# Layer norms, rotary attention and an expert-choice mixture over eight sequences

A Trainium2 kernel in raw Bass, and a series of changes to it. Each change is traced through the code, then its result is given.

The kernel takes eight sequences through two layer norms, rotary attention with 16 heads, an output projection and eight experts that pick their rows from sorted gate scores. Each engine has its own instruction stream. While PE and ACT work through the 32 cycles of one block's attention, jobs through the PSUM bank `side` prepare the next block and project the previous one, and the first block is prepared beforehand across all eight banks. F32R operands are split into high and low parts, and the expert phase reuses attention buffers through views. Counted semaphores order the engines and DMAs against one another, and a `Tally` such as `dve_a` lets DVE wait for its own marked instructions.

## The inputs

The reference program's inputs, by name, type and shape:

~~~text
L0_attn_x: float32 [8, 1024, 256]
L0_attn_ln_w: float32 [256]
L0_attn_ln_b: float32 [256]
L0_attn_Wq: float32 [256, 256]
L0_attn_bq: float32 [256]
L0_attn_Wk: float32 [256, 256]
L0_attn_bk: float32 [256]
L0_attn_Wv: float32 [256, 256]
L0_attn_bv: float32 [256]
L0_attn_Wo: float32 [256, 256]
L0_attn_bo: float32 [256]
L0_ffn_gate_w: float32 [256, 8]
L0_ffn_Wg: float32 [8, 256, 512]
L0_ffn_Wu: float32 [8, 256, 512]
L0_ffn_Wd: float32 [8, 512, 256]
~~~

## The kernel

This version passes the check below. Parts that the changes do not touch are left out, as marked.

~~~python
from contextlib import ExitStack
import concourse.bass as bass
import numpy as np
from concourse import mybir
ACT = mybir.ActivationFunctionType
ALU = mybir.AluOpType
AX_X = mybir.AxisListType.X
F32 = mybir.dt.float32
F32R = mybir.dt.float32r
BF16 = mybir.dt.bfloat16
U32 = mybir.dt.uint32
P = 128
LN_EPS = 1e-5
NHEAD = 16
NEXPERT = 8
DMA = 16
HPG = 4
KEYS_W = 32
NPART = 2
LANE = 64
LANES = P // LANE
NPAIR = HPG // LANES
RING = 3
PROBS = 3
KEPT = 3
SCORE_LIMIT = 78.0
VALUE_LIMIT = 20.0
class Tally:
    def __init__(self, sem, per):
        self.sem, self.per, self.base, self.count, self.limit = sem, per, 0, 0, per
    def start(self, n, spans=1):
        self.base, self.count, self.limit = n * self.per, 0, spans * self.per
    def mark(self, instruction):
        instruction.then_inc(self.sem, 1)
        self.count += 1
        assert self.count <= self.limit
    def skip(self, eng, n):
        eng.sem_inc(self.sem, n)
        self.count += n
    def settle(self, eng, wait=None):
        if wait:
            wait(eng, self.sem, self.base + self.count)
        else:
            eng.wait_ge(self.sem, self.base + self.count)
    def end(self):
        assert self.count == self.limit, (self.count, self.limit)
def build(nc, x, ln_w, ln_b, wq_t, wk_t, wv_t, wo_t, bq, bk, bv, bo, gate_w, wg, wu, wd,
          cos, sin, ident, row0, heads, out):
    T, D = x.shape
    NB = 8
    S = T // NB
    TT = S // P
    DC = D // P
    HALF = S // 2
    HT = HALF // P
    HD = D // NHEAD
    HR = HD // 2
    NG = NHEAD // HPG
    KT = S // P
    STEPS = NG * 2 * KT
    ROWS = 3 * HD
    SHIFT = ROWS
    FULL = ROWS + NPART
    SCALE = float(HD) ** -0.5
    E = NEXPERT
    CAP = 2 * S // E
    BE = NB * E
    LISTS = 2 * BE
    F = wg.shape[2]
    FC = F // P
    q_dram = nc.dram_tensor("q_parts", (NB, NPART, 2, HR, NHEAD, S), F32).ap()
    k_dram = nc.dram_tensor("k_parts", (NB, NPART, 2, HR, NHEAD, S), F32).ap()
    shift_dram = nc.dram_tensor("shift_parts", (NB, NG, NPART, HPG * KT, P), F32).ap()
    o_dram = nc.dram_tensor("o_sums", (NB, 2, NG, HPG, 2, HD, HALF), F32).ap()
    rec_dram = nc.dram_tensor("den_recs", (NB, 2, NHEAD, HALF), F32).ap()
    xn_dram = nc.dram_tensor("xn_rows", (T, D), F32).ap()
    outer = ExitStack()
    with outer:
        def sem(name):
            return outer.enter_context(nc.semaphore(name))
        def keep(name, shape, dt):
            return outer.enter_context(nc.sbuf_tensor(name, shape, dt))
        ident_sb = keep("ident_sb", [P, P], F32)
        row0_sb = keep("row0_sb", [LISTS, 1], F32)
        affinity = keep("affinity", [P, HT, 2, BE], F32)
        top_gate = keep("top_gate", [LISTS, CAP], F32)
        top_row = keep("top_row", [LISTS, CAP], U32)
        with ExitStack() as inner:
            program(nc, inner, locals())
def program(nc, ctx, g):
    (T, D, NB, S, TT, DC, HALF, HT, HD, HR, NG, KT, STEPS, ROWS, SHIFT, FULL, SCALE, E, CAP, BE, LISTS, F, FC) = (
        g[k] for k in "T D NB S TT DC HALF HT HD HR NG KT STEPS ROWS SHIFT FULL SCALE E CAP BE LISTS F FC".split())
    wg, wu, wd = (g[k] for k in "wg wu wd".split())
    SLOTS = 4 * P
    ST = SLOTS // P
    HALVES = CAP // P
    UNITS = NB * HALVES // ST
    COLS = NB * HALVES
    GATE, UP, DOWN = range(3)
    WEIGHTS = 3
# ... lines 101 to 104 left out
    def sb(name, shape, dt=F32):
        return ctx.enter_context(nc.sbuf_tensor(name, shape, dt))
    def ps(name, shape):
        return ctx.enter_context(nc.psum_tensor(name, shape, F32))
    def sem(name):
        return ctx.enter_context(nc.semaphore(name))
    w_hi = [sb(f"w_hi{i}", [P, DC, D], F32R) for i in range(4)]
    w_lo = [sb(f"w_lo{i}", [P, DC, D], F32R) for i in range(4)]
    WQ, WK, WV, WO = range(4)
# ... lines 114 to 117 left out
    bv_sb, bo_sb = sb("bv_sb", [P, D]), sb("bo_sb", [P, D])
    minus_half = sb("minus_half", [P, HT])
    heads_sb, heads_bf = sb("heads_sb", [P, KEYS_W]), sb("heads_bf", [P, KEYS_W], BF16)
    peaks = sb("peaks", [P, 4])
    norms = sb("norms", [1, P])
    terms = sb("terms", [1, KEYS_W + 2 * P + 1])
    bound = sb("bound", [1, NB])
    xin, xn, z = (sb(n, [P, HT, D]) for n in ("xin", "xn", "z"))
    stats = sb("stats", [P, HT, 6])
    mv1, mv2 = sb("mv1", [P, HT, 2]), sb("mv2", [P, HT, 2])
    ve1, ve2 = sb("ve1", [P, HT]), sb("ve2", [P, HT])
    rstd1, rstd2 = sb("rstd1", [P, HT]), sb("rstd2", [P, HT])
    grown, offset = sb("grown", [P, KEPT, TT]), sb("offset", [P, KEPT, TT])
    xnT = sb("xnT", [P, DC, HALF])
    znT = sb("znT", [P, DC, HALF])
    zn_hi, zn_lo = sb("zn_hi", [P, DC, S], F32R), sb("zn_lo", [P, DC, S], F32R)
    lg_max, lg_sum, lg_rec = (sb(n, [P, HT]) for n in ("lg_max", "lg_sum", "lg_rec"))
    lg, lg_exp = sb("lg", [P, HT, E]), sb("lg_exp", [P, HT, E])
    qk = sb("qk", [P, 4, HALF])
    rot = sb("rot", [P, 4, HALF])
    square = [sb(f"square{i}", [P, HALF], BF16) for i in range(4)]
    parts = [sb(f"parts{i}", [P, NPART, 2, HALF], F32R) for i in range(2)]
    v_sb = sb("v_sb", [P, KT, D])
    q_stack = [sb(f"q_stack{i}", [P, NPAIR, S], F32R) for i in range(2)]
    k_stack = [sb(f"k_stack{i}", [P, NPAIR, S], F32R) for i in range(2)]
    v_ones = [sb(f"v_ones{i}", [P, KT, HPG, KEYS_W]) for i in range(2)]
    probs = [sb(f"probs{i}", [P, HPG, HALF]) for i in range(PROBS)]
    row_max = sb("row_max", [P, HPG * KT])
    neg_max = sb("neg_max", [HPG * KT, P])
    shift = sb("shift", [HPG * KT, NPART, P], F32R)
    o_sb = [sb(f"o_sb{i}", [P, HALF]) for i in range(2)]
    num, rec = sb("num", [P, DC, HALF]), sb("rec", [P, DC, HALF])
    den, den_rec = sb("den", [P, NHEAD * HALF // P]), sb("den_rec", [P, NHEAD * HALF // P])
    at_hi = [sb(f"at_hi{i}", [P, DC, 2 * P], F32R) for i in range(2)]
    at_lo = [sb(f"at_lo{i}", [P, DC, 2 * P], F32R) for i in range(2)]
    base = sb("base", [P, TT, D])
    top_scores = znT[0:LISTS, 0, :]
    late_x, late_xn = (probs[1][:, i:i + 2, :].rearrange("p i (t n) -> p (i t) n", n=D) for i in (0, 2))
    late_z = probs[2][:, 0:2, :].rearrange("p i (t n) -> p (i t) n", n=D)
    score = [ps(f"score{i}", [P, 2, HALF]) for i in range(RING)]
    o_ps = ps("o_ps", [P, HALF])
    side = ps("side", [P, HALF])
    def wide(half):
        return half.rearrange("p (c n) -> p c n", c=DC)
    def tall(half):
        return half.rearrange("p (f n) -> p f n", f=FC)
    row_f, gate_f = rot[:, 0, 0:CAP], rot[:, 0, CAP:2 * CAP]
    first_rows, first_wins = (rot[:, 1, i * P:(i + 1) * P].rearrange("p (h n) -> p h n", h=HALVES) for i in range(2))
    gates_flat, rows_flat = rot[:, 1, 2 * P:3 * P], rot[:, 1, 3 * P:4 * P].bitcast(U32)
    gates_all, rows_all = (v.rearrange("p (e b h) -> p e b h", e=E, b=NB) for v in (gates_flat, rows_flat))
    rows_now = [rot[:, 2, i * ST:(i + 1) * ST].bitcast(U32) for i in range(UNITS)]
    w_raw = [xin[:, :, :].rearrange("p (c a) n -> p c (a n)", c=DC),
             xn[:, :, :].rearrange("p (c a) n -> p c (a n)", c=DC), z[:, :, :]]
    low_part = parts[0][:, :, :, :].rearrange("p k a n -> p k (a n)")
    we_hi = [[wide(zn_hi[:, 0, :]), wide(zn_hi[:, 1, :]), tall(zn_lo[:, 0, :])],
             [wide(q_stack[0][:, 0, :]), wide(q_stack[0][:, 1, :]), tall(q_stack[1][:, 0, :])]]
    we_lo = [[wide(zn_lo[:, 1, :]), wide(low_part[:, 0, :]), tall(low_part[:, 1, :])],
             [wide(q_stack[1][:, 1, :]), wide(k_stack[0][:, 0, :]), tall(k_stack[0][:, 1, :])]]
    xs = [qk[:, 2 * i:2 * i + 2, :].rearrange("p i (t n) -> p (i t) n", n=D) for i in range(2)]
    x_hi, x_lo = parts[1][:, 0, :, :], parts[1][:, 1, :, :]
    silu, h = [probs[1][:, i, :] for i in range(2)], [probs[1][:, 2 + i, :] for i in range(2)]
    h_hi = k_stack[1][:, :, :].rearrange("p i (a n) -> p (i a) n", n=SLOTS)
    h_lo = [w[:, :, :].rearrange("p c n -> p (c n)") for w in (w_hi[WQ], w_hi[WK], w_hi[WV], w_lo[WQ])]
    y = [[probs[2][:, 2 * i + t // 2, t % 2 * D:(t % 2 + 1) * D] for t in range(ST)] for i in range(2)]
    g_ps, u_ps, xt_ps = ([score[i][:, 0, :], score[i][:, 1, :]] for i in range(3))
    d_ps = [o_ps[:, :], side[:, :]]
    def rows_ps(t):
        return (d_ps[0], d_ps[1], g_ps[(FC - 1) % 2], u_ps[(FC - 1) % 2])[t][:, 0:D]
    row_cast, row_added, top_merged, top_spread = (
        sem(n) for n in ("row_cast", "row_added", "top_merged", "top_spread"))
    w_in, w_high, w_split = sem("w_in"), sem("w_high"), sem("w_split")
    rows_set = sem("rows_set")
    gathered = [sem(f"gathered{i}") for i in range(2)]
    scattered = [sem(f"scattered{i}") for i in range(UNITS)]
    xt_full, x_high, x_split = sem("xt_full"), sem("x_high"), sem("x_split")
    gate_full, up_full, silu_done, h_done, h_high, h_split = (
        sem(n) for n in ("gate_full", "up_full", "silu_done", "h_done", "h_high", "h_split"))
    down_full, y_scaled = sem("down_full"), sem("y_scaled")
    const_in, table_in, weights_in = sem("const_in"), sem("table_in"), sem("weights_in")
    ones_set, zeros_set, heads_set, passed = sem("ones_set"), sem("zeros_set"), sem("heads_set"), sem("passed")
    const_set, weights_split, weights_high = sem("const_set"), sem("weights_split"), sem("weights_high")
    x_in, xn_out = sem("x_in"), sem("xn_out")
    stats1_done, stats2_done, rstd1_done, rstd2_done = (
        sem(n) for n in ("stats1_done", "stats2_done", "rstd1_done", "rstd2_done"))
    xn_ready, z_ready = sem("xn_ready"), sem("z_ready")
    side_full, side_free, act_free = sem("side_full"), sem("side_free"), sem("act_free")
    gate_cleared, lg_ready = sem("gate_cleared"), sem("lg_ready")
    zn_high, parts_high, half_turned = sem("zn_high"), sem("parts_high"), sem("half_turned")
    late_x_in, q_ready, early_in = sem("late_x_in"), sem("q_ready"), sem("early_in")
    late_in = [sem(n) for n in ("late_q_in", "late_k_in")]
    part_out = [sem(n) for n in ("q_part_out", "k_part_out")]
    qk_copied, first_x_in = sem("qk_copied"), sem("first_x_in")
    zn_ready, lg_exped, aff_done = sem("zn_ready"), sem("lg_exped"), sem("aff_done")
    parts_ready, parts_out = sem("parts_ready"), sem("parts_out")
    v_ones_ready = sem("v_ones_ready")
    stack_in = [sem(f"stack_in{i}") for i in range(2)]
# ... lines 214 to 229 left out
    HPC = P // HD
    QUARTERS = S // (2 * P)
    CONSTS, TABLES = 9, 4
    CYCLES, PAIRS = STEPS // 2, STEPS * NPAIR
    GROUP_PAIRS = PAIRS // NG
    EXTRA_STEP = 51
    assert EXTRA_STEP % 3 == 0 and (STEPS - 1 - EXTRA_STEP) % 3 == 0 and (PAIRS - 2) % RING == 0
    FIRST_JOBS = (("x", 0, 0), ("x", 0, 1), ("z", 0, 0), ("z", 0, 1), ("logits", 0), ("qk", 0, 0), ("qk", 0, 1),
# ... lines 238 to 240 left out
    NEXT_JOBS = {2: ("x", 0, 0), 3: ("x", 0, 1), 4: ("z", 0, 0), 5: ("z", 0, 1), 6: ("logits", 0),
# ... lines 242 to 245 left out
    SECOND_JOBS = {c + (c < 9): job for c, job in NEXT_JOBS.items()}
    PREV_JOBS = {9: ("wo", 0), 15: ("wo", 1), 23: ("wo", 2), 30: ("wo", 3)}
    LAST_JOBS = {0: ("top",), 9: ("wo", 0), 15: ("wo", 1), 23: ("wo", 2), 27: ("lists",), 30: ("wo", 3)}
    END_JOBS = (("wo", 0), ("wo", 1), ("wo", 2), ("wo", 3))
    NFIRST, NNEXT = len(FIRST_JOBS), len(NEXT_JOBS) + len(PREV_JOBS)
    class Jobs:
        def __init__(self, base, by_cycle, order=None):
            self.base, self.by_cycle = base, by_cycle
            order = order or [by_cycle[c] for c in sorted(by_cycle)]
            self.offset = {job: i for i, job in enumerate(order)}
        def before(self, job):
            return self.base + self.offset[job]
        def done(self, job):
            return self.base + (self.offset[job] + 1)
# ... lines 260 to 268 left out
    def by_act(job):
        return job[0] in ("x", "z", "qk")
# ... lines 271 to 275 left out
    NACT = sum(by_act(job) for job in FIRST_JOBS)
    last_jobs = jobs_of(NB - 1)
    end_jobs = Jobs(last_jobs.base + len(LAST_JOBS), None, END_JOBS)
    def jobs_drained(n, job):
        return (first_jobs if n == 0 else jobs_of(n - 1)).drained(job)
    def first_raw(th, k):
        return qk[:, k, :] if th == 0 else (rec, num)[k // 2][:, k % 2, :]
    FIRST_BANKS = tuple(score[i][:, w, :] for i in range(RING) for w in range(2)) + (o_ps[:, :], side[:, :])
    WEIGHT_CYCLE = (20, 21, 22)
    LISTS_CYCLE = 25
    LOW_CYCLE = (28, 29, 30)
    END_BANKS = {("wo", q): (q // 2, q % 2) for q in range(QUARTERS)}
    ROUTER_CYCLE = (9, 19)
    SPLIT_CYCLE = (7, 8, 17, 18)
    LIMIT = (SCORE_LIMIT / SCALE) ** 2
    LIMIT_BITS = int(np.float32(LIMIT).view(np.int32))
    PARTS_DMA = 2 * DMA
    STACK_DMA = 4 * LANES * DMA
    SHIFT_DMA = LANES * DMA
    O_DMA = (HPG + 1) * DMA
    TOP_OPS = 3 * CAP // 8
    TOP_PACE = 4
    def ring_of(p):
        return p % RING if p < PAIRS - 2 else p - (PAIRS - 2)
    def pairs_since(p):
        return next(n for n in range(1, PAIRS) if ring_of((p - n) % PAIRS) == ring_of(p))
# ... lines 302 to 317 left out
    def passes_on(eng, *counts):
        for s, n in counts:
            eng.sem_inc(s, n)
    block = ctx.enter_context(nc.Block())
    @block.sync
    def _(sp):
# ... lines 324 to 334 left out
        assert len(consts) == CONSTS and len(tables) == TABLES
        sp.dma_start(xin[:, :, :], x[0:HALF, :].rearrange("(t p) n -> p t n", p=P)).then_inc(first_x_in, DMA)
        sp.wait_ge(gate_cleared, 1)
        for to, of in consts:
# ... lines 339 to 361 left out
        def store_part(n, th, src):
            dram, landed = (q_dram, k_dram)[src], part_out[src] if n == 0 else parts_out
            sp.dma_start(dram[n, :, :, :, :, th * HALF:(th + 1) * HALF].rearrange("p a i h n -> (i h) (p a) n"),
                         parts[src][:, :, :, :].bitcast(F32).rearrange("k p a n -> k (p a) n")).then_inc(landed, DMA)
        def store_parts(n, th):
            hold(sp, parts_ready, 2 * n + th + 1)
# ... lines 368 to 399 left out
        def load_base(d):
            hold(sp, y_out, 2 * DMA * d)
            rows = x[bass.ds(d * S, S), :].rearrange("(t p) n -> p t n", p=P)
            sp.dma_start(base[:, :, :], rows).then_inc(base_in, DMA)
        def spread_rec(d, qh):
            hold(sp, den_done, 2 * d + qh + 1)
# ... lines 406 to 422 left out
        def attend(b, nxt, prev):
            wide = scores_wide(sp, b)
            jobs = jobs_of(b)
            shift_rows(b, 0, wide)
            if prev is not None:
                store_o(prev, 2 * NG - 1)
                load_den(prev, 1)
            hold(sp, exp_done, b * PAIRS)
            load_stack(b, 1)
            if prev is not None:
                load_base(prev)
            store_o(b, 0)
            hold(sp, exp_done, b * PAIRS + GROUP_PAIRS)
            shift_rows(b, 1, wide)
            if prev is not None:
                load_num(prev, 1)
                spread_rec(prev, 1)
            load_stack(b, 2)
            store_o(b, 1)
            store_o(b, 2)
            if nxt is not None:
                store_parts(nxt, 0)
            else:
                sp.wait_ge(xn_out, 2 * DMA * NB)
                sp.wait_ge(side_free, jobs.base)
                load_weights(0)
            hold(sp, exp_done, b * PAIRS + 2 * GROUP_PAIRS)
            shift_rows(b, 2, wide)
            load_stack(b, 3)
            if prev is not None:
                store_y(prev, 0, jobs)
            store_o(b, 3)
            store_o(b, 4)
            hold(sp, exp_done, b * PAIRS + 3 * GROUP_PAIRS)
            shift_rows(b, 3, wide)
            store_o(b, 5)
            if nxt is not None:
                store_parts(nxt, 1)
                first_stack(nxt)
            store_o(b, 6)
            load_den(b, 0)
            load_num(b, 0)
            spread_rec(b, 0)
            if prev is not None:
                store_y(prev, 1, jobs)
# ... lines 468 to 498 left out
    def _(pool):
        pool.memset(gate_sb[:, :, :], 0.0).then_inc(gate_cleared, 1)
        pool.dma_start(late_x, x[HALF:S, :].rearrange("(t p) n -> p t n", p=P)).then_inc(late_x_in, DMA)
        pool.memset(minus_half[:, :], -0.5).then_inc(const_set, 1)
        pool.memset(k_stack[1][:, :, :].bitcast(F32), 1.0).then_inc(ones_set, 1)
        def load_x(n, th):
            hold(pool, xn_ready, 2 * n + th)
            pool.dma_start(xin[:, :, :], x[bass.ds(n * S + th * HALF, HALF), :]
                           .rearrange("(t p) n -> p t n", p=P)).then_inc(x_in, DMA)
        def deviations(n, th):
            u = 2 * n + th
# ... lines 510 to 550 left out
        def attend(b, nxt, prev):
            if nxt is not None:
                deviations(nxt, 0)
                load_x(nxt, 1)
                store_xn(nxt, 0)
            set_v(b, 1)
            if nxt is not None:
                deviations(nxt, 1)
                store_xn(nxt, 1)
            set_v(b, 2)
            if nxt is not None:
                squares(nxt, 0)
            set_v(b, 3)
            if nxt is not None:
                squares(nxt, 1)
                if nxt + 1 < NB:
                    load_x(nxt + 1, 0)
                hold(pool, side_free, jobs_of(b).done(("v", KT // 2 - 1)))
                set_v(nxt, 0)
# ... lines 570 to 574 left out
        for i in range(2):
            pool.memset(v_ones[i][:, :, :, :], 1.0).then_inc(const_set, 1)
        store_xn(0, 1)
        load_x(1, 0)
# ... lines 579 to 585 left out
        pool.wait_ge(xn_out, 2 * DMA * NB)
        pool.wait_ge(parts_ready, 2 * NB)
        pool.wait_ge(top_spread, 2)
        pool.wait_ge(side_free, last_jobs.done(("lists",)))
# ... lines 590 to 598 left out
    def _(act):
# ... lines 600 to 602 left out
        def high_weights(e, m):
            act.wait_ge(w_in, WEIGHTS * DMA * (e + 1))
            act.copy(we_hi[e % 2][m], w_raw[m]).then_inc(w_high, 1)
        def turned(unit):
            for c in range(DC):
                act.wait_ge(xt_full, DC * unit + c + 1)
                act.copy(x_hi[:, c, :], xt_ps[c]).then_inc(x_high, 1)
        def high(unit, f):
            act.wait_ge(h_done, FC * unit + f + 1)
            act.copy(h_hi[:, f, :], h[f % 2]).then_inc(h_high, 1)
        def expert_unit(unit):
            e, bp = unit // UNITS, unit % UNITS
            for f in range(FC):
                act.wait_ge(gate_full, FC * unit + f + 1)
                act.activation(silu[f % 2], g_ps[f % 2], ACT.Silu).then_inc(silu_done, 1)
                if f > 0:
                    high(unit, f - 1)
            high(unit, FC - 1)
            if unit + 1 < E * UNITS:
                turned(unit + 1)
            if bp < WEIGHTS and e + 1 < E:
                high_weights(e + 1, bp)
        def attend(b, nxt, prev):
            for s in range(STEPS):
                at = b * STEPS + s
                need(act, pv_done, at - steps_since(s) + 1)
                for i in range(NPAIR):
                    p = NPAIR * s + i
                    act.wait_ge(qk_done, b * PAIRS + p + 1)
                    act.activation(probs[probs_of(s)][:, 2 * i:2 * i + 2, :], score[ring_of(p)][:, :, :], ACT.Exp,
                                   scale=SCALE).then_inc(exp_done, 1)
                for th in range(2):
                    if nxt is not None and s == 2 * ROUTER_CYCLE[th] + 1:
                        router(nxt, th)
                for m in range(WEIGHTS):
                    if nxt is None and s == 2 * WEIGHT_CYCLE[m] + 1:
                        act.wait_ge(side_free, last_jobs.base)
                        high_weights(0, m)
        def first_high(th, s):
            if th == 1:
                act.wait_ge(part_out[s], DMA)
            act.wait_ge((half_turned, rotated)[s], th + 1)
            act.copy(parts[s][:, 0, :, :], qk[:, 2 * s:2 * s + 2, :]).then_inc(parts_high, 1)
        def first_turned(bank, job):
            kind, th, c = job
            if kind == "x":
                act.copy(xnT[:, c, :], bank).then_inc(act_free, 1)
            else:
# ... lines 651 to 654 left out
                if c == DC - 1:
                    act.wait_ge(*first_jobs.drained(job))
                    act.copy(zn_hi[:, :, th * HALF:(th + 1) * HALF], znT[:, :, :]).then_inc(zn_high, 1)
        def first_qk(bank, th, k):
            bias = (bq_sb, bk_sb)[k // 2][:, k % 2:k % 2 + 1]
# ... lines 660 to 696 left out
    def _(pe):
# ... lines 698 to 835 left out
        def attend(b, nxt, prev):
            wide = scores_wide(pe, b)
            jobs = jobs_of(b)
            for c in range(CYCLES):
                if c % KT == 0:
                    hg = c // KT
                    if b == 0 and hg == 0:
                        pe.wait_ge(early_in, STACK_DMA)
                    else:
                        pe.wait_ge(stack_in[hg % 2], (b * (NG // 2) + hg // 2 + hg % 2) * STACK_DMA)
                    with pe.If(wide):
                        if b == 0 and hg == 0:
                            pe.wait_ge(late_in[1], STACK_DMA // 2)
                            pe.wait_ge(late_in[0], STACK_DMA // 2)
                        maxima(b, hg, b * STEPS + 2 * c)
                    with pe.Else():
                        passes_on(pe, (max_full, HPG * KT), (max_turned, 1))
                scores(b, 2 * c)
                for s in (2 * c - 2, 2 * c - 1):
                    if s >= 0:
                        weigh(b, s)
                    elif prev is not None:
                        weigh(prev, STEPS + s)
                scores(b, 2 * c + 1)
                if c in jobs.by_cycle:
                    job = jobs.by_cycle[c]
                    pe.wait_ge(side_free, jobs.before(job))
                    run_job(jobs, job, nxt, prev, side[:, :])
# ... lines 864 to 902 left out
        def down(unit):
            k = unit // UNITS % 2
            def part(t, fs):
                at = slice(t * P, (t + 1) * P)
                for f in fs:
                    pe.wait_ge(h_split, FC * unit + f + 1)
                    for i, (ht, wt) in enumerate(((h_hi[:, f, at], we_hi), (h_lo[f][:, at], we_hi), (h_hi[:, f, at], we_lo))):
                        last = pe.matmul(rows_ps(t), ht, wt[k][DOWN][:, f, :],
                                         start=i == 0 and f == 0, stop=i == 2 and f == FC - 1)
# ... lines 912 to 922 left out
        for unit in range(E * UNITS):
# ... lines 924 to 928 left out
            if unit == 0:
                pe.wait_ge(o_copied, NB * 2 * NG)
                pe.wait_ge(side_free, end_jobs.base)
            down(unit)
            for job in END_JOBS:
# ... lines 934 to 937 left out
    def _(dve):
        def stats_of(n, src, mv, done):
            for t in range(HT):
                last = dve.bn_stats(stats[:, t, :], src[:, t, :])
            dve_n.mark(last)
            dve_n.settle(dve, hold)
            for t in range(HT):
                last = dve.bn_aggr(mv[:, t, :], stats[:, t, :])
            last.then_inc(done, 1)
        def scaled(to, src, mv, rstd, ready=None):
            for t in range(HT):
                last = dve.tensor_scalar(to[:, t, :], src[:, t, :], mv[:, t, 0:1], rstd[:, t:t + 1],
                                         ALU.subtract, ALU.mult)
            last.then_inc(ready, 1)
        def norm1(n, th):
            u = 2 * n + th
            dve_n.start(u)
            if u == 1:
                dve.wait_ge(late_x_in, DMA)
                dve.wait_ge(stats2_done, 1)
            elif u == 0:
                dve.wait_ge(first_x_in, DMA)
            else:
                dve.wait_ge(x_in, DMA * (u - 1))
            stats_of(n, late_x if u == 1 else xin, mv1, stats1_done)
        def norm2(n, th):
            u = 2 * n + th
            dve.wait_ge(rstd1_done, u + 1)
            kept = (slice(None), n % KEPT, slice(th * HT, (th + 1) * HT))
            dve.tensor_scalar(grown[kept], rstd1[:, :], 1.0, None, ALU.add)
            dve.scalar_tensor_tensor(offset[kept], mv1[:, :, 0], -1.0, rstd1[:, :], ALU.mult, ALU.mult)
            if u > 1:
                dve.wait_ge(xn_out, DMA * u)
            to, of = (late_xn, late_x) if u == 1 else (xn, xin)
            scaled(to, of, mv1, rstd1, xn_ready)
            dve.wait_ge(xn_ready, u + 1)
            stats_of(n, to, mv2, stats2_done)
            dve_n.end()
        def norm3(n, th):
            dve.wait_ge(rstd2_done, 2 * n + th + 1)
            if n == 0 and th == 1:
                scaled(late_z, late_xn, mv2, rstd2, z_ready)
            else:
                scaled(z, xn, mv2, rstd2, z_ready)
        def turned_x(bank, th, c):
            dve.tensor_copy(xnT[:, c, :], bank[:, :]).then_inc(side_free, 1)
        def turned_z(bank, n, th, c, drained):
# ... lines 985 to 988 left out
            if c == DC - 1:
                cols = slice(th * HALF, (th + 1) * HALF)
                dve_a.start(2 * n + th)
                dve.wait_ge(*drained)
                dve_a.mark(dve.tensor_copy(zn_hi[:, :, cols], znT[:, :, :]))
                dve_a.settle(dve)
                low_z(th)
        def low_z(th):
            cols = slice(th * HALF, (th + 1) * HALF)
            dve.tensor_tensor(zn_lo[:, :, cols], znT[:, :, :], zn_hi[:, :, cols], ALU.subtract)\
               .then_inc(zn_ready, 1)
        def logits(bank, n, th):
            dve.wait_ge(zn_ready, 2 * n + th + 1)
            turned = znT[:, 0, 0:P]
            dve.transpose(turned, bank[:, 0:P]).then_inc(side_free, 1)
            dve.wait_ge(*jobs_drained(n, ("logits", th)))
            view = turned.rearrange("p (s e) -> p s e", e=KEYS_W)[:, :, 0:E]
            dve_a.mark(dve.tensor_reduce(lg_max[:, :], view, AX_X, ALU.max))
            dve_a.settle(dve)
            dve.tensor_tensor(lg[:, :, :], view, lg_max[:, :].unsqueeze(2).to_broadcast([P, HT, E]),
                              ALU.subtract).then_inc(lg_ready, 1)
        def affinities(n, th):
            u = 2 * n + th
            dve.wait_ge(lg_exped, u + 1)
            dve_a.mark(dve.tensor_reduce(lg_sum[:, :], lg_exp[:, :, :], AX_X, ALU.add))
            dve_a.settle(dve)
            dve_a.mark(dve.reciprocal(lg_rec[:, :], lg_sum[:, :]))
            dve_a.settle(dve)
            for t in range(HT):
                last = dve.tensor_scalar(affinity[:, t, th, bass.ds(n * E, E)], lg_exp[:, t, :],
                                         lg_rec[:, t:t + 1], None, ALU.mult)
            last.then_inc(aff_done, 1)
# ... lines 1021 to 1031 left out
        def first_products(th, s):
            cols = slice(th * HALF, (th + 1) * HALF)
            copied = {(0, 0): 0, (0, 1): 2, (1, 1): 4, (1, 0): 6}[th, s]
            a, b = first_raw(th, 2 * s), first_raw(th, 2 * s + 1)
            dve.wait_ge(qk_copied, copied + 1)
            dve.tensor_tensor(rot[:, 0, :], a, cos_sb[:, cols], ALU.mult)
            dve.tensor_tensor(rot[:, 2, :], a, sin_sb[:, cols], ALU.mult)
            dve.wait_ge(qk_copied, copied + 2)
            dve.tensor_tensor(rot[:, 1, :], b, sin_sb[:, cols], ALU.mult)
            dve_a.mark(dve.tensor_tensor(rot[:, 3, :], b, cos_sb[:, cols], ALU.mult))
        def rotary(s, n=None):
            dve_a.settle(dve)
            dve.tensor_tensor(qk[:, 2 * s, :], rot[:, 0, :], rot[:, 1, :], ALU.subtract)
            last = dve.tensor_tensor(qk[:, 2 * s + 1, :], rot[:, 2, :], rot[:, 3, :], ALU.add)
            if s == 1:
                last.then_inc(rotated, 1)
            elif n == 0:
                last.then_inc(half_turned, 1)
            else:
                dve_a.mark(last)
        def norm_peaks(bank, th):
            dve.tensor_reduce(peaks[0:2 * KEYS_W, th:th + 1], bank[0:2 * KEYS_W, :], AX_X, ALU.max)\
               .then_inc(side_free, 1)
        def value_peak(jobs):
            dve.wait_ge(*jobs.drained(("v", KT // 2 - 1)))
            dve.tensor_reduce(peaks[:, 2:3], v_sb[:, :, :].rearrange("p t d -> p (t d)"), AX_X,
                              ALU.max, apply_absolute_value=True).then_inc(v_peaked, 1)
        def limits(bank, n):
            dve_f.start(n)
            dve_f.mark(dve.tensor_reduce(norms[:, :], bank[0:1, 0:2 * P].rearrange("o (h c) -> o c h", h=2),
                                         AX_X, ALU.max))
            dve.tensor_scalar(terms[:, KEYS_W:KEYS_W + P], bank[0:1, 2 * P:3 * P], LIMIT / VALUE_LIMIT, None, ALU.mult)
            dve.tensor_scalar(terms[:, KEYS_W + P:KEYS_W + 2 * P], bank[0:1, 3 * P:4 * P], -LIMIT / VALUE_LIMIT, None,
# ... lines 1065 to 1068 left out
            to = bound[:, n:n + 1] if isinstance(n, int) else bound[:, bass.ds(n, 1)]
            dve_f.mark(dve.tensor_reduce(to, terms[:, :], AX_X, ALU.max))
            dve_f.settle(dve, hold)
            dve_f.mark(dve.tensor_copy(terms[:, KEYS_W + 2 * P:], to))
# ... lines 1073 to 1075 left out
        def split(n, th, s):
# ... lines 1077 to 1080 left out
            else:
                dve.wait_ge(rotated, u + 1)
            to, of = parts[s], qk[:, 2 * s:2 * s + 2, :]
            dve_a.mark(dve.tensor_copy(to[:, 0, :, :], of))
            dve_a.settle(dve)
            last = dve.tensor_tensor(to[:, 1, :, :], of, to[:, 0, :, :], ALU.subtract)
            if s == 0:
                dve_a.mark(last)
            else:
                last.then_inc(parts_ready, 1)
                dve_a.end()
        def first_low(th, s):
            if (th, s) == (1, 0):
                dve.wait_ge(part_out[0], DMA)
                dve.wait_ge(half_turned, 2)
                dve_a.mark(dve.tensor_copy(parts[0][:, 0, :, :], qk[:, 0:2, :]))
                dve_a.settle(dve)
            else:
                dve.wait_ge(parts_high, th + s + 1)
            dve.tensor_tensor(parts[s][:, 1, :, :], qk[:, 2 * s:2 * s + 2, :], parts[s][:, 0, :, :], ALU.subtract)\
               .then_inc((q_ready, parts_ready)[s], 1)
        def values(bank, n, pair):
            if pair == 0:
                need(dve, v_ones_ready, NG * n)
            for t in range(2):
                last = dve.tensor_tensor(v_sb[:, 2 * pair + t, :], bank[:, t * D:(t + 1) * D], bv_sb[:, :], ALU.add)
            last.then_inc(side_free, 1)
        def widen(d, t):
            dve.scalar_tensor_tensor(base[:, t, :], base[:, t, :], grown[:, d % KEPT, t:t + 1], bo_sb[:, :],
                                     ALU.mult, ALU.add)
        def add_base(bank, d, quarter):
            for i in range(2):
                t = 2 * quarter + i
                last = dve.scalar_tensor_tensor(base[:, t, :], bank[:, i * D:(i + 1) * D],
                                                offset[:, d % KEPT, t:t + 1], base[:, t, :], ALU.add, ALU.add)
            last.then_inc(side_free, 1)
        def affinities_in(bank):
            blocks = P // KEYS_W
            dve.tensor_copy(top_scores.rearrange("l (t s r) -> l t s r", t=blocks, s=HT),
                            bank[0:LISTS, :].rearrange("l (s t r) -> l t s r", s=HT, t=blocks)).then_inc(side_free, 1)
        def order_lists():
            own, other = slice(0, BE), slice(BE, LISTS)
# ... lines 1123 to 1131 left out
        def merge_lists(bank):
# ... lines 1133 to 1138 left out
            dve.tensor_tensor(gates_all.rearrange("p e b h -> p h b e"),
                              first_wins.rearrange("p h (b e) -> p h b e", e=E),
                              gates_of[1].rearrange("p h (b e) -> p h b e", e=E), ALU.max).then_inc(top_spread, 1)
            dve.tensor_tensor(first_wins, first_wins, gates_of[1], ALU.is_ge)
            dve.tensor_tensor(first_rows, first_rows, rows_of[1], ALU.subtract).then_inc(top_merged, 1)
# ... lines 1144 to 1151 left out
        def low_weights(e, m):
            dve.wait_ge(w_high, WEIGHTS * e + m + 1)
            dve.tensor_tensor(we_lo[e % 2][m], w_raw[m], we_hi[e % 2][m], ALU.subtract).then_inc(w_split, 1)
        def turned(unit):
            for c in range(DC):
                dve.wait_ge(x_high, DC * unit + c + 1)
                dve.tensor_tensor(x_lo[:, c, :], xt_ps[c], x_hi[:, c, :], ALU.subtract).then_inc(x_split, 1)
        def low(unit, f):
            dve.wait_ge(h_high, FC * unit + f + 1)
            dve.tensor_tensor(h_lo[f], h[f % 2], h_hi[:, f, :], ALU.subtract).then_inc(h_split, 1)
        def expert_unit(unit):
            e, bp, par = unit // UNITS, unit % UNITS, unit % 2
# ... lines 1164 to 1212 left out
        def copy_o(b, il):
            i = b * 2 * NG + il
            dve.wait_ge(pv_done, (i + 1) * KT)
            need(dve, o_out[il % 2], (b * NG + il // 2) * O_DMA)
            dve.tensor_copy(o_sb[il % 2][:, :], o_ps[:, :]).then_inc(o_copied, 1)
# ... lines 1218 to 1237 left out
        def maxima(b, hg):
            u, n = b * NG + hg, HPG * KT
            dve_b.start(u)
            for k in range(n):
                dve.wait_ge(max_full, u * n + k + 1)
                dve.tensor_reduce(row_max[:, k:k + 1], score[k % 2][:, :, :].rearrange("p a n -> p (a n)"),
                                  AX_X, ALU.max).then_inc(max_free, 1)
            dve.wait_ge(max_turned, u + 1)
            need(dve, shift_out, DMA * u)
# ... lines 1247 to 1265 left out
        def attend(b, nxt, prev):
            wide = scores_wide(dve, b)
            jobs = jobs_of(b)
            for c in range(CYCLES):
                if c % KT == 0:
                    with dve.If(wide):
                        maxima(b, c // KT)
                    with dve.Else():
                        passes_on(dve, (max_free, HPG * KT), (dve_b.sem, dve_b.per), (shift_ready, 1))
                if nxt is not None and c == 0:
                    norm1(nxt, 0)
                    norm2(nxt, 0)
                if c % 4 == 0 and c > 0:
                    copy_o(b, c // 4 - 1)
                elif c == 0 and prev is not None:
                    copy_o(prev, 2 * NG - 1)
                if prev is not None:
                    if c in SPLIT_CYCLE:
                        quarter_split(prev, SPLIT_CYCLE.index(c))
                    if c == 7:
                        invert(prev, 1)
                if nxt is not None:
                    if c == 6:
                        norm1(nxt, 1)
                    elif c == 9:
                        norm2(nxt, 1)
                    elif c in (1, 10):
                        norm3(nxt, c // 10)
                    elif c in (13, 21):
                        affinities(nxt, c // 21)
                    elif c == 28:
                        value_peak(jobs)
                    if c in (11, 21):
                        products(jobs, c // 21, 0)
                    elif c in (12, 22):
                        rotary(0)
                    elif c in (14, 23):
                        products(jobs, c // 23, 1)
                    elif c in (15, 24):
                        rotary(1)
                    if c in (13, 22):
                        split(nxt, c // 22, 0)
                    elif c in (15, 24):
                        split(nxt, c // 24, 1)
                else:
                    for op in range(min(TOP_PACE * max(c - 1, 0), TOP_OPS), min(TOP_PACE * c, TOP_OPS)):
                        take_top(op)
                    if c == LISTS_CYCLE:
                        order_lists()
                if c == 30:
                    invert(b, 0)
                if c in jobs.by_cycle:
                    take(jobs, jobs.by_cycle[c], nxt, prev, side[:, :])
                if nxt is None and c in LOW_CYCLE:
                    if c == LOW_CYCLE[0]:
                        dve.wait_ge(parts_out, NB * 2 * PARTS_DMA)
                    low_weights(0, LOW_CYCLE.index(c))
        dve.memset(peaks[:, :], 0.0).then_inc(zeros_set, 1)
        dve.memset(terms[:, :], 0.0).then_inc(zeros_set, 1)
        dve.memset(k_stack[0][:, :, :].bitcast(F32), 1.0).then_inc(ones_set, 1)
        dve.memset(q_stack[0][:, :, :].bitcast(F32), 0.0).then_inc(ones_set, 1)
        def first(*job):
            take(first_jobs, job, 0, None, FIRST_BANKS[first_jobs.offset[job] % len(FIRST_BANKS)])
        def first_weights(pair):
            dve.wait_ge(weights_high, 2 * pair + 2)
            for i in range(2 * pair, 2 * pair + 2):
                last = dve.tensor_tensor(w_lo[i][:, :, :], raw_weights[i], w_hi[i][:, :, :], ALU.subtract)
            last.then_inc(weights_split, 1)
        def first_low_z(th):
            dve.wait_ge(zn_high, th + 1)
            low_z(th)
        norm1(0, 0)
        norm2(0, 0)
        norm1(0, 1)
        norm3(0, 0)
        first_weights(0)
        norm2(0, 1)
        dve.wait_ge(zeros_set, 2)
        dve_a.start(0, 2)
        first_low_z(0)
        first_weights(1)
        norm3(0, 1)
        dve.wait_ge(const_in, CONSTS * DMA)
        dve.tensor_copy(heads_bf[:, :], heads_sb[:, :]).then_inc(heads_set, 1)
        first("logits", 0)
        dve.wait_ge(table_in, TABLES * DMA)
        first_products(0, 0)
        rotary(0, 0)
        affinities(0, 0)
        first_low_z(1)
        first_low(0, 0)
        dve.wait_ge(half_turned, 1)
        first_products(0, 1)
        rotary(1, 0)
        first("square", 0)
        dve.wait_ge(rotated, 1)
        first_products(1, 1)
        first_low(0, 1)
        dve.wait_ge(parts_ready, 1)
        rotary(1, 0)
        first("v", 0)
        first("v", 1)
        first_low(1, 1)
        first("v", 2)
        first("v", 3)
        value_peak(first_jobs)
        first("square", 1)
        first("logits", 1)
        first("peak")
        dve.wait_ge(act_free, NACT)
        passes_on(dve, (side_free, NACT))
        dve.wait_ge(rotated, 2)
        first_products(1, 0)
        dve.wait_ge(q_ready, 1)
        rotary(0, 0)
        first_low(1, 0)
        affinities(0, 1)
        dve_a.skip(dve, 2 * dve_a.per - dve_a.count)
        dve_a.end()
        attend(0, 1, None)
        for b in range(1, NB - 1):
            attend(b, b + 1, b - 1)
        attend(NB - 1, None, NB - 2)
        copy_o(NB - 1, 2 * NG - 1)
        turned(0)
        for unit in range(E * UNITS):
            expert_unit(unit)
def kernel(**inputs):
    import numpy as np
    import concourse.bacc as bacc
    from concourse.bass_utils import run_bass_kernel_spmd as run
    x = np.ascontiguousarray(inputs["L0_attn_x"])
    NB, S, D = x.shape
    HD = D // NHEAD
    order = np.arange(D).reshape(NHEAD, HD // 2, 2).transpose(2, 1, 0).reshape(D)
    inv_freq = np.float32(1.0) / np.float32(10000.0) ** (np.arange(0, HD, 2, dtype=np.float32) / np.float32(HD))
    angle = np.outer(np.arange(S, dtype=np.float32), inv_freq).astype(np.float32)
    def columns(v):
        return v.reshape(-1, P).T
    arrays = {
# ... lines 1406 to 1420 left out
    args = {k: nc.dram_tensor(f"in_{k}", v.shape, mybir.dt.from_np(v.dtype), kind="ExternalInput").ap()
            for k, v in arrays.items()}
    out = nc.dram_tensor("out_0", (NB * S, D), F32, kind="ExternalOutput").ap()
# ... lines 1424 to 1427 left out
~~~

## The check

Each version is built for the chip and then run in the instruction-level simulator with its race detector on. The run must end, and the outputs must be finite and agree with the reference within bounds. A version can fail by a data race (a PSUM bank conflict among them), a semaphore race, a deadlock, NaN or inf, wrong values, a read of memory that it has not written, or a refusal by the build. The simulator fills memory that was never written with NaN and refuses most reads of bytes that still belong to an earlier tile.

## Change 1, to the kernel above

~~~diff
--- before.py
+++ after.py
@@ -1376,7 +1376,6 @@
         passes_on(dve, (side_free, NACT))
         dve.wait_ge(rotated, 2)
         first_products(1, 0)
-        dve.wait_ge(q_ready, 1)
         rotary(0, 0)
         first_low(1, 0)
         affinities(0, 1)
~~~

The change removes the DVE wait on `q_ready` that stood between `first_products(1, 0)` and the `rotary(0, 0)` of the second half. Two things are to be checked: whether the remaining waits, `dve_a.settle` among them, order the read of `qk[:, 0:2, :]` in `first_low(0, 0)` before `rotary(0, 0)` overwrites it, and whether every other engine's reads of the first half's `qk[:, 0:2, :]` are over by then.

`q_ready` reaches 1 through `first_low(0, 0)`, a DVE subtraction that reads `qk[:, 0:2, :]`. The later `rotary(0, 0)` opens with `dve_a.settle(dve)`. The marks before it are one from `logits` of half 0, one from `first_products(0, 0)`, two from `affinities(0, 0)`, and one each from `first_products(0, 1)`, `first_products(1, 1)`, `logits` of half 1 and `first_products(1, 0)`. The settle therefore awaits 8. The Trainium skill's PSUM page says that VectorE's queue is strict FIFO and that an engine-attached increment fires on completion. The eighth mark sits far behind the subtraction, so a count of 8 means the read is over.

ACT's `first_high(0, 0)` copies the same rows and raises `parts_high`. `first_high(0, 1)` needs `rotated` at 1, which DVE raises only after `first_low(0, 0)`, so the first increment is that of `(0, 0)`. `first_low(0, 0)` waits for it, so ACT's read ends before the subtraction starts. The deleted wait was met by that same DVE instruction and told nothing more about other engines; every order remains.

Verdict: it passes the check.

Result: the version passed the check.

## Change 2, to the kernel above

~~~diff
--- before.py
+++ after.py
@@ -1,3 +1,4 @@
+import itertools
 from contextlib import ExitStack
 import concourse.bass as bass
 import numpy as np
@@ -133,6 +134,9 @@
     zn_hi, zn_lo = sb("zn_hi", [P, DC, S], F32R), sb("zn_lo", [P, DC, S], F32R)
     lg_max, lg_sum, lg_rec = (sb(n, [P, HT]) for n in ("lg_max", "lg_sum", "lg_rec"))
     lg, lg_exp = sb("lg", [P, HT, E]), sb("lg_exp", [P, HT, E])
+    gate_sum = sb("gate_sum", [P, E])
+    moments_of = sb("moments_of", [P, 2, HT])
+    moments = stats[:, 0:2, 0:HT]
     qk = sb("qk", [P, 4, HALF])
     rot = sb("rot", [P, 4, HALF])
     square = [sb(f"square{i}", [P, HALF], BF16) for i in range(4)]
@@ -152,6 +156,7 @@
     at_lo = [sb(f"at_lo{i}", [P, DC, 2 * P], F32R) for i in range(2)]
     base = sb("base", [P, TT, D])
     top_scores = znT[0:LISTS, 0, :]
+    gate_wide = base[:, :, :].rearrange("p t (d e) -> p (t d) e", e=E)
     late_x, late_xn = (probs[1][:, i:i + 2, :].rearrange("p i (t n) -> p (i t) n", n=D) for i in (0, 2))
     late_z = probs[2][:, 0:2, :].rearrange("p i (t n) -> p (i t) n", n=D)
     score = [ps(f"score{i}", [P, 2, HALF]) for i in range(RING)]
@@ -174,9 +179,9 @@
     we_lo = [[wide(zn_lo[:, 1, :]), wide(low_part[:, 0, :]), tall(low_part[:, 1, :])],
              [wide(q_stack[1][:, 1, :]), wide(k_stack[0][:, 0, :]), tall(k_stack[0][:, 1, :])]]
     xs = [qk[:, 2 * i:2 * i + 2, :].rearrange("p i (t n) -> p (i t) n", n=D) for i in range(2)]
-    x_hi, x_lo = parts[1][:, 0, :, :], parts[1][:, 1, :, :]
+    x_hi, x_lo = (k_stack[1][:, i, :].rearrange("p (c n) -> p c n", c=DC) for i in range(2))
     silu, h = [probs[1][:, i, :] for i in range(2)], [probs[1][:, 2 + i, :] for i in range(2)]
-    h_hi = k_stack[1][:, :, :].rearrange("p i (a n) -> p (i a) n", n=SLOTS)
+    h_hi = parts[1][:, :, :, :].rearrange("p k a n -> p (k a) n")
     h_lo = [w[:, :, :].rearrange("p c n -> p (c n)") for w in (w_hi[WQ], w_hi[WK], w_hi[WV], w_lo[WQ])]
     y = [[probs[2][:, 2 * i + t // 2, t % 2 * D:(t % 2 + 1) * D] for t in range(ST)] for i in range(2)]
     g_ps, u_ps, xt_ps = ([score[i][:, 0, :], score[i][:, 1, :]] for i in range(3))
@@ -194,6 +199,9 @@
         sem(n) for n in ("gate_full", "up_full", "silu_done", "h_done", "h_high", "h_split"))
     down_full, y_scaled = sem("down_full"), sem("y_scaled")
     const_in, table_in, weights_in = sem("const_in"), sem("table_in"), sem("weights_in")
+    gate_in, gate_summed = sem("gate_in"), sem("gate_summed")
+    moments_set, moments_turned = sem("moments_set"), sem("moments_turned")
+    moments_used, lg_spread = sem("moments_used"), sem("lg_spread")
     ones_set, zeros_set, heads_set, passed = sem("ones_set"), sem("zeros_set"), sem("heads_set"), sem("passed")
     const_set, weights_split, weights_high = sem("const_set"), sem("weights_split"), sem("weights_high")
     x_in, xn_out = sem("x_in"), sem("xn_out")
~~~

The change moves `x_hi` and `x_lo` onto `k_stack[1]` and `h_hi` onto `parts[1]`, and adds an import, two buffers, two views and six semaphores. Two things are to be checked: whether all earlier users of `k_stack[1]` and `parts[1]` have finished before the expert phase writes the moved views, and whether the added buffers and semaphores fit beside those already allocated.

Both homes hold 2,048 F32R per partition. The views keep their shapes, [P, 2, 512] twice and [P, 4, 512], and `we_hi` and `we_lo` touch neither buffer, so the views trade places. PE last reads `k_stack[1]` in block 7's group 3. On DVE, `copy_o(NB - 1, 2 * NG - 1)` waits for `pv_done` at 64 * 8 = 512, the final weighing, before `turned(0)` writes `x_lo`. ACT's `turned(0)` stands in program order behind block 7's `attend` loop, whose last exponential waits for `qk_done` at 8 * 128 = 1,024, every score. `parts[1]` is written later than before: `high(0, 0)` follows `turned(0)` in ACT's strict FIFO.

`gate_sum` and `moments_of` take 32 bytes each; `moments` and `gate_wide` are views. The printed buffers sum to 203,992 bytes, `cos_sb` and `sin_sb` over S columns to 8,192. With 64 more that is 212,248 of about 212,800, leaving about 550 for the small buffers in the lines left out, such as `gate_sb`, `bq_sb` and `bk_sb`. The 68 printed semaphores become 74 of the core's 256, beside those defined in the lines left out, such as `pv_done`.

Verdict: it passes the check.

Result: the version passed the check.

## Change 3, to the kernel above

~~~diff
--- before.py
+++ after.py
@@ -1096,7 +1096,7 @@
                 dve_a.mark(dve.tensor_copy(parts[0][:, 0, :, :], qk[:, 0:2, :]))
                 dve_a.settle(dve)
             else:
-                dve.wait_ge(parts_high, th + s + 1)
+                dve.wait_ge(parts_high, 2 * th + s + 1)
             dve.tensor_tensor(parts[s][:, 1, :, :], qk[:, 2 * s:2 * s + 2, :], parts[s][:, 0, :, :], ALU.subtract)\
                .then_inc((q_ready, parts_ready)[s], 1)
         def values(bank, n, pair):
~~~

The change makes `first_low` wait for `parts_high` at `2 * th + s + 1` in place of `th + s + 1`, which alters the count only for `first_low(1, 1)`. Two things are to be checked: whether the increments of `parts_high` reach the new count without depending on later DVE work, and whether that count implies that the second half's copy into `parts[1][:, 0, :, :]` is complete.

`first_low(1, 0)` takes the `if` branch and makes its own copy on DVE, so the formula serves three calls: 1, 2 and, for `first_low(1, 1)`, 2 + 1 + 1 = 4 where 3 stood. ACT raises `parts_high` by one in each `first_high(th, s)`, after waiting for `(half_turned, rotated)[s]` at `th + 1`. When DVE comes to `first_low(1, 1)` it has issued one `rotary(0, 0)` and two `rotary(1, 0)`, so `half_turned` stops at 1 and `rotated` at 2. That admits the copies for (0, 0), (0, 1) and (1, 1), which is three increments.

A fourth never comes: ACT calls `first_high` only for these three, and the copy for (1, 0) is DVE's own in `first_low(1, 0)`, which does not raise `parts_high`. DVE holds at `parts_high` 4 with 3 present, and the count never moves.

As for the copy into `parts[1][:, 0, :, :]`, the three increments already include (1, 1), so its data is ready. DVE still stops there, and `first("v", 2)` with all behind it never runs.

Verdict: it deadlocks.

Result: the version deadlocked.

~~~text
DeadlockException: Deadlock detected!
simulate(): machine quiescent with 18 timeline(s) still parked — deadlock:
  core 0 I-1515: parked on SemWait { wait: SyncWait { sync_type: semaphore, id: 144, ant_name: Some("side_free"), wait_mode: sem_ge_imm, wait_value: Some(6), wait_reg: None }, receive_overhead_ns: 35 }
  core 0 I-1517: parked on DeviceAcquire { device: Engine { engine: Pool, component: WAIT_STAGE }, role: OTHER, parts: DeviceParts { mask: 65535, mode: 0 } }
  core 0 I-1519: parked on DeviceAcquire { device: Engine { engine: Pool, component: WAIT_STAGE }, role: OTHER, parts: DeviceParts { mask: 65535, mode: 0 } }
  core 0 I-1521: parked on DeviceAcquire { device: Engine { engine: Pool, component: WAIT_STAGE }, role: OTHER, parts: DeviceParts { mask: 65535, mode: 0 } }
[cut]
~~~

## Change 4, on top of change 1

~~~diff
--- before.py
+++ after.py
@@ -1361,7 +1361,6 @@
         dve.wait_ge(rotated, 1)
         first_products(1, 1)
         first_low(0, 1)
-        dve.wait_ge(parts_ready, 1)
         rotary(1, 0)
         first("v", 0)
         first("v", 1)
~~~

The change removes the DVE wait on `parts_ready` between `first_low(0, 1)` and the second half's `rotary(1, 0)`. Two things are to be checked: whether the read of `qk[:, 2:4, :]` in `first_low(0, 1)` is ordered before `rotary(1, 0)` overwrites it, given the count that `dve_a.settle` awaits, and whether all other engines' reads of the first half's `qk[:, 2:4, :]` are over by then.

`first_low(0, 1)` is a DVE subtraction that reads `qk[:, 2:4, :]`. Its only increment is `parts_ready`; it carries no `dve_a` mark. The next DVE call, `rotary(1, 0)`, begins with `dve_a.settle(dve)` and then writes `qk[:, 2 * s, :]` with s = 1. The marks so far are one from `logits`, one from `first_products(0, 0)`, two from `affinities(0, 0)`, one from `first_products(0, 1)` and one from `first_products(1, 1)`. The settle awaits 6, and the sixth mark is on the last product, issued just before the subtraction. A count of 6 can be reached while the subtraction is still reading `qk[:, 2, :]`, so the write has no semaphore order behind that read.

The other engine's read is covered: ACT's `first_high(0, 1)` raises `parts_high` to 2, and `first_low(0, 1)` waits for that count before it starts.

What remains is a write-after-read inside DVE. VectorE's strict FIFO starts the subtraction first, but no wait puts the end of its reads before the write, and the check demands one: a data race on `qk`.

Verdict: it fails with a data race.

Result: the version failed with a data race.

~~~text
RaceCondition: Single-core race (core 0)
WRITE(qk) without proper synchronization with prior op READ(qk) which is DVE instruction #91, but this WRITE is only synchronized with DVE instructions through #90.
Prior Instruction I-21805 : DVE TensorTensor wait:S[parts_high]>=2 out=[dt.float32r@parts1_set+1024:[[2048, 128], [1, 1024]]] in=[dt.float32@qk_set+1024:[[2048, 128], [1, 1024]], dt.float32r@parts1_set:[[2048, 128], [1, 1024]]] op=AluOpType.subtract  update:S[parts_ready]++1
Current Instruction I-21807 : DVE TensorTensor wait:S[dve_a]>=6 out=[dt.float32@qk_set+1024:[[2048, 128], [1, 512]]] in=[dt.float32@rot_set:[[2048, 128], [1, 512]], dt.float32@rot_set+512:[[2048, 128], [1, 512]]] op=AluOpType.subtract 
~~~

## Change 5, to the kernel above

~~~diff
--- before.py
+++ after.py
@@ -955,10 +955,8 @@
             if u == 1:
                 dve.wait_ge(late_x_in, DMA)
                 dve.wait_ge(stats2_done, 1)
-            elif u == 0:
-                dve.wait_ge(first_x_in, DMA)
             else:
-                dve.wait_ge(x_in, DMA * (u - 1))
+                dve.wait_ge(x_in, DMA * max(u, 1))
             stats_of(n, late_x if u == 1 else xin, mv1, stats1_done)
         def norm2(n, th):
             u = 2 * n + th
~~~

The change drops the `first_x_in` wait from `norm1` and has every half but `u == 1` wait for `x_in` at `DMA * max(u, 1)`. Two things are to be checked: whether the loads that raise `x_in` to each new count can be issued before the `norm1` that awaits it has run, and whether the first half's load into `xin` is ordered before `norm1(0, 0)` reads it.

Pool's `load_x(n, th)` raises `x_in` by 16 per load, after `hold(pool, xn_ready, 2 * n + th)`. The first such load is `load_x(1, 0)`, which needs `xn_ready` at 2; the old `DMA * (u - 1)` gave u = 2 exactly that load's 16. `xn_ready` rises once per `norm2`, in `scaled(to, of, mv1, rstd1, xn_ready)`. The new line makes u = 0 ask for `DMA * max(u, 1)` = 16.

So `norm1(0, 0)` waits at 16 with `x_in` at 0. Behind it in DVE's in-order stream stand `norm2(0, 0)` and `norm2(0, 1)`, so `xn_ready` stays 0. `load_x(1, 0)` needs 2, is not issued, and `x_in` stays 0: the circle is closed. The same fault waits at u = 2, which asks for 32 although `load_x(1, 1)` needs the `norm2(1, 0)` behind it, but `norm1(0, 0)` comes first.

The first half is loaded by SP's `sp.dma_start(xin[:, :, :], ...)` on `first_x_in`, which `norm1` no longer awaits. That read would be unordered, yet the blocked wait stands ahead of `bn_stats`, so the deadlock is met instead.

Verdict: it deadlocks.

Result: the version deadlocked.

~~~text
DeadlockException: Deadlock detected!
simulate(): machine quiescent with 71 timeline(s) still parked — deadlock:
  core 0 I-1489: parked on SemWait { wait: SyncWait { sync_type: semaphore, id: 137, ant_name: Some("stats1_done"), wait_mode: sem_ge_imm, wait_value: Some(1), wait_reg: None }, receive_overhead_ns: 35 }
  core 0 I-1491: parked on DeviceAcquire { device: Engine { engine: Pool, component: WAIT_STAGE }, role: OTHER, parts: DeviceParts { mask: 65535, mode: 0 } }
  core 0 I-1493: parked on DeviceAcquire { device: Engine { engine: Pool, component: WAIT_STAGE }, role: OTHER, parts: DeviceParts { mask: 65535, mode: 0 } }
  core 0 I-1495: parked on DeviceAcquire { device: Engine { engine: Pool, component: WAIT_STAGE }, role: OTHER, parts: DeviceParts { mask: 65535, mode: 0 } }
[cut]
~~~
